# A change to a kernel

A Trainium2 kernel in Tile. Each change is traced through the code before it is run; then its result is given, and at the end why.

## The inputs

From the reference program:

~~~python
kernel_name = 'mk_recurrent_d1_jaxref_r4_78e0d2'
~~~

The reference program's inputs, by name, type and shape:

~~~text
L0_attn_x: float32 [8, 512, 512]
L0_attn_Wq: float32 [512, 512]
L0_attn_Wk: float32 [512, 512]
L0_attn_Wv: float32 [512, 512]
L0_attn_Wo: float32 [512, 512]
L0_attn_Wg1: float32 [512, 32]
L0_attn_Wg2: float32 [32, 512]
L0_attn_norm_weight: float32 [512]
L0_ffn_gate_w: float32 [16, 512]
L0_ffn_Wg: float32 [16, 512, 128]
L0_ffn_Wu: float32 [16, 512, 128]
L0_ffn_Wd: float32 [16, 128, 512]
L0_ffn_sWg: float32 [512, 128]
L0_ffn_sWu: float32 [512, 128]
L0_ffn_sWd: float32 [128, 512]
L0_ffn_shared_gate_w: float32 [512, 1]
~~~

## The kernel

This version passes the check below.

~~~python
from contextlib import ExitStack, contextmanager, nullcontext
import numpy as np
import concourse.bass as bass
import concourse.tile as tile
from concourse import mybir
from concourse._compat import with_exitstack
from concourse.ap import dram_disjoint_views
F32 = mybir.dt.float32
F16 = mybir.dt.float16
I32 = mybir.dt.int32
U32 = mybir.dt.uint32
AF = mybir.ActivationFunctionType
ALU = mybir.AluOpType
AX = mybir.AxisListType
P = 128
B, N, D = 8, 512, 512
H, HD = 16, 32
G, HG = 4, 4
C = 128
NC = N // C
NT = B * NC
KC = D // P
E, F, TOPK = 16, 128, 4
EA = E + 1
RK = HD
Q = 32
LN_EPS, RMS_EPS = 1e-5, 1e-6
BASE = 10000.0
NB = (B * N * TOPK + E * (P - 1)) // P
WE = KC * 2 * F + D
TMP = 4
FIRST = 2
NBQ = -(-NB // 4)
BURST = 16
SWAP = [(i + HD // 2) % HD for i in range(HD)]
def shape_constants():
    f = np.float32
    c = {}
    lam = -(f(2.0) ** (f(-8.0) * (np.arange(H, dtype=f) + f(1.0)) / f(H))).astype(f)
    i = np.arange(C, dtype=f)
    diff = i[None, :] - i[:, None]
    dec = np.exp(lam[None, :, None] * np.maximum(diff, f(0.0))[:, None, :])
    c["dmask"] = np.where(diff[:, None, :] >= 0, dec, f(0.0))
    dq = np.exp(lam[:, None] * (i[None, :] + f(1.0)))
    c["dq"] = np.repeat(dq.reshape(G, HG, 1, C), HD, axis=2).reshape(G, P, C).transpose(1, 0, 2)
    c["dk"] = np.exp(lam[None, :] * (f(C) - f(1.0) - i[:, None]))
    lc = np.exp(lam * f(C))
    c["lamc"] = np.repeat(lc.reshape(G, HG, 1), HD, axis=2).reshape(G, P).T
    half = HD // 2
    theta = (f(BASE) ** (f(-2.0) * np.arange(half, dtype=f) / f(HD))).astype(f)
    ang = (np.arange(N, dtype=f)[None, :] * theta[:, None]).astype(f)
    c["cos"] = np.tile(np.cos(ang), (2 * HG, 1))
    c["sin"] = np.tile(np.concatenate([-np.sin(ang), np.sin(ang)], axis=0), (HG, 1))
    c["ident"] = np.eye(P)
    sel = np.zeros((P, H - HG + Q))
    exp = np.zeros((H, G, P))
    for g in range(G):
        for j in range(HG):
            sel[j * HD : (j + 1) * HD, H - HG + j] = 1.0 / HD
            exp[g * HG + j, g, j * HD : (j + 1) * HD] = 1.0
    c["sel"] = sel
    c["four"] = np.tile(np.eye(Q), (P // Q, P // Q))
    c["fold"] = np.tile(np.eye(Q)[:, :EA], (P // Q, 1))
    c["tri"] = np.triu(np.ones((P, P)), 1)
    c["iota_e"] = np.tile(np.arange(E), (P, 1))
    c["reset"] = np.tile((np.arange(NT) > 0)[None], (P, E)).reshape(P, E * NT)
    out = {k: np.ascontiguousarray(v.reshape(P, -1), dtype=f) for k, v in c.items()}
    out["exp"] = exp.reshape(H, D).astype(f)
    out["iota_b"] = (np.arange(P, dtype=f)[:, None] // Q * NBQ + np.arange(NBQ, dtype=f)).astype(f)
    out["count"] = np.tile(np.repeat(np.arange(NB), BURST), (P, 1)).astype(np.float16)
    out["token"] = (
        np.arange(NT)[None, :] * P + np.arange(P)[:, None] - B * N // 2).astype(np.float16)
    return out
@with_exitstack
def tile_block(ctx: ExitStack, tc: tile.TileContext, a: dict, out: bass.AP):
    nc = tc.nc
    PSUM = bass.MemoryType.PSUM
    x = a["x"]
    dram = ctx.enter_context(tc.tile_pool(name="dram", bufs=1, space=bass.MemoryType.DRAM))
    const = ctx.enter_context(tc.tile_pool(name="const", bufs=1))
    pp = ctx.enter_context(tc.tile_pool(name="pp", bufs=1, space=PSUM))
    def bank(tag, name):
        return pp.tile([P, 512], F32, tag=tag, name=name, bufs={"a": 4, "k": 1, "m": 1, "d": 2}[tag])
    xn_d = dram.tile([B * N, D + E], F32, name="xn_d", tag="xn_d")
    xT_d = [dram.tile([P, KC * N], F32, name=f"xT_d{b}", tag=f"xT_d{b}") for b in range(B)]
    sh_d = [dram.tile([N, D], F32, name=f"sh_d{b}", tag=f"sh_d{b}") for b in range(B)]
    s_d = [dram.tile([N, D], F32, name=f"s_d{b}", tag=f"s_d{b}") for b in range(FIRST)]
    y_d = dram.tile([NB * P, D], F32, name="y_d", tag="y_d")
    def load(pool, name, shape, dt=F32):
        t = pool.tile(shape, dt, tag=name, name=name, bufs=1)
        flat = t if len(shape) == 2 else t.rearrange(
            "p a b -> p (a b)" if len(shape) == 3 else "p a b c -> p (a b c)")
        nc.sync.dma_start(flat, a[name])
        return t
    def load_w(pool, name):
        t = pool.tile([P, KC, D], F32, tag=name, name=name, bufs=1)
        nc.sync.dma_start(t, a[name].rearrange("(k p) n -> p k n", p=P))
        return t
    eps_ln = const.tile([P, 1], F32, tag="eps_ln", name="eps_ln")
    nc.vector.memset(eps_ln, LN_EPS)
    eps_rms = const.tile([P, 1], F32, tag="eps_rms", name="eps_rms")
    nc.vector.memset(eps_rms, RMS_EPS)
    left = ExitStack()
    right = ExitStack()
    ctx.enter_context(left)
    ctx.enter_context(right)
    att = ctx.enter_context(tc.tile_pool(name="att", bufs=1, side="left"))
    scr1 = left.enter_context(tc.tile_pool(name="scr1", bufs=1, side="left"))
    p1 = right.enter_context(tc.tile_pool(name="p1", bufs=1, side="right"))
    xs_of = {}
    def load_x(b):
        t = p1.tile([P, NC, D], F32, tag="x", name=f"x_{b}", bufs=3)
        nc.sync.dma_start(t, x[b].rearrange("(t p) d -> p t d", p=P))
        xs_of[b] = t
    load_x(0)
    ident = load(const, "ident", [P, P])
    rt_w = load(p1, "rt_w", [P, KC, Q])
    fold = load(p1, "fold", [P, EA])
    load_x(1)
    sw = p1.tile([P, WE], F32, tag="sw", name="sw", bufs=1)
    nc.sync.dma_start(sw, a["experts"][:, E, :])
    iota_e = load(p1, "iota_e", [P, E])
    tri = load(p1, "tri", [P, P])
    reset = load(p1, "reset", [P, E * NT])
    token = load(const, "token", [P, NT], F16)
    iota_b = load(p1, "iota_b", [P, NBQ])
    ones = p1.tile([P, P], F32, tag="ones", name="ones")
    nc.vector.memset(ones, 1.0)
    load_x(2)
    wv = load_w(const, "wv")
    wg1 = load(const, "wg1", [P, KC, Q])
    wg2 = load(const, "wg2", [P, P])
    four = load(const, "four", [P, P])
    wge = load(const, "wge", [P, D])
    wk = load_w(const, "wk")
    cos = load(const, "cos", [P, N])
    sin = load(const, "sin", [P, N])
    wq = load_w(const, "wq")
    dk = load(const, "dk", [P, H])
    lamc = load(const, "lamc", [P, G])
    dq = load(const, "dq", [P, G, C])
    dmask = load(const, "dmask", [P, H, C])
    sel = load(const, "sel", [P, H - HG + Q])
    nw = load(const, "nw", [P, G])
    wo = load_w(const, "wo")
    for g in range(G):
        nc.vector.tensor_scalar(wo[:, g, :], wo[:, g, :], nw[:, g : g + 1], None, ALU.mult)
    w4 = p1.tile([P, NT, TOPK], F32, tag="w4", name="w4")
    posi = const.tile([P, TOPK, NT], I32, tag="posi", name="posi")
    sp = const.tile([P, 2, TOPK * NT], F16, tag="slot", name="sp")
    eoff = const.tile([P, 2, NBQ], I32, tag="eoff", name="eoff")
    def of_block(what, i):
        return eoff[i // NBQ * Q : i // NBQ * Q + 1, what, i % NBQ : i % NBQ + 1]
    idx = p1.tile([P, TOPK, NT], F32, tag="idx", name="idx")
    last_pe = []
    @contextmanager
    def on_pe():
        with tc.issue_after(last_pe[-1]) if last_pe else nullcontext():
            yield
        traced = nc.cur_bb.bb.instructions
        last_pe.append(next(
            i for i in reversed(traced) if i.engine == mybir.EngineType.PE))
    xT_of, xT1_of, plT_of, lg_of, h1_of, sg_of = ({} for _ in range(6))
    oh = p1.tile([P, TOPK, E, NT], F32, tag="oh", name="oh")
    mask = p1.tile([P, E, NT], F32, tag="mask", name="mask")
    def norm(b):
        xs = xs_of[b]
        mv = p1.tile([P, NC, 2], F32, tag="mv", name=f"mv_{b}", bufs=2)
        for t in range(NC):
            st = p1.tile([P, 6], F32, tag="st", name=f"st_{b}_{t}", bufs=4)
            nc.vector.bn_stats(st, xs[:, t, :])
            nc.vector.bn_aggr(mv[:, t, :], st)
        rstd = p1.tile([P, NC], F32, tag="rstd", name=f"rstd_{b}", bufs=2)
        nc.scalar.activation(rstd, mv[:, :, 1], AF.Sqrt, bias=eps_ln, scale=1.0)
        nc.vector.reciprocal(rstd, rstd)
        for t in range(NC):
            nc.vector.tensor_scalar(
                xs[:, t, :], xs[:, t, :], mv[:, t, 0:1], rstd[:, t : t + 1],
                ALU.subtract, ALU.mult)
        nc.sync.dma_start(
            xn_d[b * N : (b + 1) * N, :D].rearrange("(t p) d -> p t d", p=P), xs)
    def turn(b):
        xs = xs_of.pop(b)
        if b:
            xT = p1.tile([P, KC, N], F32, tag="xT1", name=f"xT1_{b}", bufs=2)
        else:
            xT = xT_of[b] = att.tile([P, KC, N], F32, tag="xT", name=f"xT_{b}", bufs=1)
        xT1_of[b] = xT
        for k in range(KC):
            ps = bank("a", f"psT_{b}_{k}")
            with on_pe():
                for t in range(NC):
                    nc.tensor.transpose(
                        ps[:, t * P : (t + 1) * P], xs[:, t, k * P : (k + 1) * P], ident)
            nc.scalar.copy(xT[:, k, :], ps)
        if b:
            nc.sync.dma_start(xT_d[b], xT.rearrange("p k n -> p (k n)"))
    def route_1(b):
        plT = bank("a", f"plT_{b}")
        with on_pe():
            for k in range(KC):
                nc.tensor.matmul(
                    plT[k * Q : (k + 1) * Q, :], lhsT=rt_w[:, k, :], rhs=xT1_of[b][:, k, :],
                    start=True, stop=True)
        lT = p1.tile([P, N], F32, tag="lT", name=f"lT_{b}", bufs=1)
        nc.vector.tensor_copy(lT, plT)
        plT_of[b] = lT
    def route_2(b):
        lT = plT_of.pop(b)
        pl = bank("a", f"pl_{b}")
        with on_pe():
            for t in range(NC):
                nc.tensor.matmul(
                    pl[:, t * EA : (t + 1) * EA], lhsT=lT[:, t * P : (t + 1) * P], rhs=fold,
                    start=True, stop=True)
        lg = p1.tile([P, NC, EA], F32, tag="lg", name=f"lg_{b}", bufs=2)
        nc.vector.tensor_copy(lg.rearrange("p t e -> p (t e)"), pl[:, : NC * EA])
        sg = p1.tile([P, NC], F32, tag="sg", name=f"sg_{b}", bufs=2)
        nc.scalar.activation(sg, lg[:, :, E], AF.Sigmoid)
        sg_of[b] = sg
        mx = p1.tile([P, NC, 8], F32, tag="mx", name=f"mx_{b}", bufs=2)
        ix = p1.tile([P, NC, 8], U32, tag="ix", name=f"ix_{b}", bufs=2)
        for t in range(NC):
            nc.vector.max(mx[:, t, :], lg[:, t, :E])
            nc.vector.max_index(ix[:, t, :], mx[:, t, :], lg[:, t, :E])
        bt = slice(b * NC, (b + 1) * NC)
        nc.vector.tensor_copy(
            idx[:, :, bt].rearrange("p r t -> p t r"), ix[:, :, :TOPK])
        e4 = p1.tile([P, NC, TOPK], F32, tag="e4", name=f"e4_{b}", bufs=2)
        nc.vector.tensor_tensor(
            e4, mx[:, :, :TOPK], mx[:, :, 0:1].to_broadcast([P, NC, TOPK]), ALU.subtract)
        nc.scalar.activation(e4, e4, AF.Exp)
        den = p1.tile([P, NC], F32, tag="den", name=f"den_{b}", bufs=2)
        nc.vector.tensor_reduce(den, e4, axis=AX.X, op=ALU.add)
        nc.vector.reciprocal(den, den)
        nc.vector.tensor_tensor(
            w4[:, bt, :], e4, den.unsqueeze(2).to_broadcast([P, NC, TOPK]), ALU.mult)
        for q in range(TOPK):
            nc.vector.tensor_tensor(
                oh[:, q, :, bt], idx[:, q, bt].unsqueeze(1).to_broadcast([P, E, NC]),
                iota_e.unsqueeze(2).to_broadcast([P, E, NC]), ALU.is_equal)
        for q in range(1, TOPK):
            nc.vector.tensor_tensor(
                mask[:, :, bt], mask[:, :, bt] if q > 1 else oh[:, 0, :, bt], oh[:, q, :, bt],
                ALU.add)
    def share_1(b):
        pg = bank("m", f"pg_{b}")
        pu = bank("d", f"pu_{b}")
        for ps, o in ((pg, 0), (pu, F)):
            with on_pe():
                for k in range(KC):
                    nc.tensor.matmul(
                        ps, lhsT=sw[:, k * 2 * F + o : k * 2 * F + o + F],
                        rhs=xT1_of[b][:, k, :], start=(k == 0), stop=(k == KC - 1))
        sl = p1.tile([P, N], F32, tag="sl", name=f"sl_{b}", bufs=2)
        nc.scalar.activation(sl, pg, AF.Silu)
        h = p1.tile([P, N], F32, tag="h1", name=f"h1_{b}", bufs=2)
        nc.vector.tensor_tensor(h, sl, pu, ALU.mult)
        h1_of[b] = h
    def share_2(b):
        h, sg = h1_of.pop(b), sg_of.pop(b)
        xT1_of.pop(b)
        sh = p1.tile([P, NC, D], F32, tag="sh1", name=f"sh1_{b}", bufs=2)
        for t in range(NC):
            py = bank("m" if t % 2 else "d", f"pys_{b}_{t}")
            with on_pe():
                nc.tensor.matmul(
                    py, lhsT=h[:, t * P : (t + 1) * P], rhs=sw[:, KC * 2 * F :],
                    start=True, stop=True)
            if t % 2:
                nc.vector.tensor_scalar(sh[:, t, :], py, sg[:, t : t + 1], None, ALU.mult)
            else:
                nc.scalar.activation(sh[:, t, :], py, AF.Copy, scale=sg[:, t : t + 1])
        nc.sync.dma_start(sh_d[b].rearrange("(t p) d -> p t d", p=P), sh)
    def sort():
        wt = p1.tile([P, NT, E], F32, tag="h1", name="wt", bufs=2)
        wr = p1.tile([P, NT, E], F32, tag="sl", name="wr", bufs=2)
        for r in range(TOPK):
            nc.gpsimd.tensor_tensor(
                wr if r else wt, oh[:, r].rearrange("p e t -> p t e"),
                w4[:, :, r : r + 1].to_broadcast([P, NT, E]), ALU.mult)
            if r:
                nc.gpsimd.tensor_tensor(wt, wt, wr, ALU.add)
        nc.sync.dma_start(xn_d[:, D:].rearrange("(t p) e -> p t e", p=P), wt)
        mf = mask.rearrange("p e t -> p (e t)")
        before = bank("a", "before")
        total = bank("a", "total")
        with on_pe():
            nc.tensor.matmul(total, lhsT=ones, rhs=mf, start=True, stop=True)
            nc.tensor.matmul(before, lhsT=tri, rhs=mf, start=True, stop=True)
        incl = p1.tile([P, E, NT], F32, tag="incl", name="incl")
        fl = incl.rearrange("p e t -> p (e t)")
        nc.vector.tensor_tensor_scan(fl, reset, total, 0.0, ALU.mult, ALU.add)
        ci = p1.tile([P, E], I32, tag="ci", name="ci")
        nc.vector.tensor_scalar(ci, incl[:, :, NT - 1], float(P - 1), None, ALU.add)
        nc.vector.tensor_scalar(ci, ci, 7, None, ALU.logical_shift_right)
        nb = p1.tile([P, E], F32, tag="nb", name="nb")
        nc.vector.tensor_copy(nb, ci)
        end = p1.tile([P, E], F32, tag="end", name="end")
        nc.vector.tensor_tensor_scan(end, ones[:, :E], nb, 0.0, ALU.mult, ALU.add)
        nc.vector.tensor_tensor(nb, end, nb, ALU.subtract)
        nc.vector.tensor_scalar(nb, nb, float(P), None, ALU.mult)
        at = p1.tile([P, E, NT], F32, tag="at", name="at")
        af = at.rearrange("p e t -> p (e t)")
        nc.vector.tensor_tensor(af, fl, total, ALU.subtract)
        nc.vector.tensor_tensor(af, af, before, ALU.add)
        nc.vector.tensor_tensor(at, at, nb.unsqueeze(2).to_broadcast([P, E, NT]), ALU.add)
        oa = p1.tile([P, TOPK, E, NT], F32, tag="x", name="oa", bufs=3)
        for r in range(TOPK):
            nc.vector.tensor_tensor(oa[:, r], oh[:, r], at, ALU.mult)
        pos = p1.tile([P, TOPK, NT], F32, tag="pos", name="pos")
        nc.vector.tensor_reduce(
            pos, oa.rearrange("p r e t -> p r t e"), axis=AX.X, op=ALU.add)
        nc.vector.tensor_copy(posi, pos)
        bl = p1.tile([P, 2, TOPK * NT], I32, tag="bl", name="bl")
        flat = posi.rearrange("p r t -> p (r t)")
        nc.vector.tensor_scalar(bl[:, 0], flat, P - 1, None, ALU.bitwise_and)
        nc.vector.tensor_scalar(bl[:, 1], flat, 7, None, ALU.logical_shift_right)
        nc.vector.tensor_copy(sp, bl)
        cm = p1.tile([P, NBQ, E], F32, tag="cm", name="cm")
        nc.vector.tensor_tensor(
            cm, end.unsqueeze(1).to_broadcast([P, NBQ, E]),
            iota_b.unsqueeze(2).to_broadcast([P, NBQ, E]), ALU.is_le)
        ef = p1.tile([P, NBQ], F32, tag="ef", name="ef")
        nc.vector.tensor_reduce(ef, cm, axis=AX.X, op=ALU.add)
        nc.vector.tensor_scalar(eoff[:, 0], ef, float(E - 1), float(WE), ALU.min, ALU.mult)
        nc.vector.tensor_scalar(eoff[:, 1], ef, float(E - 1), float(D), ALU.min, ALU.add)
    def table(room):
        acc = room[:, :NB]
        free = [2 * NB]
        half = room.bitcast(F16)
        def part(width):
            free[0] += width * BURST
            return half[:, free[0] - width * BURST : free[0]].rearrange(
                "p (q j) -> p q j", j=BURST)
        count = part(NB)
        nc.sync.dma_start(count.rearrange("p q j -> p (q j)"), a["count"])
        homes = [(part(P), part(NB)) for _ in range(2)]
        for i in range(0, TOPK * NT, BURST):
            place, block = homes[i // BURST % 2]
            lists = slice(i, i + BURST)
            nc.vector.tensor_tensor(
                place, count[:, :P], sp[:, 0, lists].unsqueeze(1).to_broadcast([P, P, BURST]),
                ALU.is_equal)
            nc.vector.tensor_tensor(
                place, place, token[:, i % NT :][:, :BURST].unsqueeze(1).to_broadcast(
                    [P, P, BURST]), ALU.mult)
            nc.vector.tensor_tensor(
                block, count, sp[:, 1, lists].unsqueeze(1).to_broadcast([P, NB, BURST]),
                ALU.is_equal)
            yield
            pn = bank("d", f"pn_{i}")
            with on_pe():
                for j in range(BURST):
                    nc.tensor.matmul(
                        pn[:, :NB], lhsT=place[:, :, j], rhs=block[:, :, j], start=(j == 0),
                        stop=(j == BURST - 1))
            if i:
                nc.vector.tensor_tensor(acc, acc, pn[:, :NB], ALU.add)
            else:
                nc.vector.tensor_copy(acc, pn[:, :NB])
        t = const.tile([P, NB], I32, tag="slot", name="slot")
        nc.vector.tensor_scalar(t, acc, float(B * N // 2), None, ALU.add)
        slots.append(t)
    other = []
    def home(b):
        return other[0] if other and (b - FIRST) % 2 else att
    def load_xT(b):
        xT = home(b).tile([P, KC, N], F32, tag="xT", name=f"xT_{b}", bufs=1)
        nc.sync.dma_start(xT.rearrange("p k n -> p (k n)"), xT_d[b])
        xT_of[b] = xT
    slots = []
    scr = [scr1]
    v_of, on_of, kT_of, qT_of, qd_of, sc_of, st_of, g1_of, rs_of, kd_of = ({} for _ in range(10))
    def value(b, t):
        if t == 0:
            v_of[b] = att.tile([P, NC, D], F32, tag="v", name=f"v_{b}", bufs=2)
        pv = bank("d" if t % 2 else "m", f"pv_{b}_{t}")
        with on_pe():
            for k in range(KC):
                nc.tensor.matmul(
                    pv, lhsT=xT_of[b][:, k, t * P : (t + 1) * P], rhs=wv[:, k, :],
                    start=(k == 0), stop=(k == KC - 1))
        nc.scalar.copy(v_of[b][:, t, :], pv)
    def gate_1(b):
        pg1 = bank("a", f"pg1_{b}")
        with on_pe():
            for k in range(KC):
                nc.tensor.matmul(
                    pg1[k * Q : (k + 1) * Q, :], lhsT=wg1[:, k, :], rhs=xT_of[b][:, k, :],
                    start=True, stop=True)
        g1_of[b] = att.tile([P, N], F32, tag="tmp", name=f"g1_{b}", bufs=TMP)
        nc.vector.tensor_copy(g1_of[b], pg1)
    def gate_2(b):
        pf = bank("a", f"pf_{b}")
        with on_pe():
            nc.tensor.matmul(pf, lhsT=four, rhs=g1_of[b], start=True, stop=True)
        g1_of[b] = att.tile([P, N], F32, tag="tmp", name=f"g2_{b}", bufs=TMP)
        nc.vector.tensor_copy(g1_of[b], pf)
    def gate_3(b):
        on_of[b] = home(b).tile([P, G, N], F32, tag="on", name=f"on_{b}", bufs=1)
        g1 = g1_of.pop(b)
        p2s = [bank("a", f"p2_{b}_{g}") for g in range(G)]
        with on_pe():
            for g in range(G):
                gq = slice(g * Q, (g + 1) * Q)
                nc.tensor.matmul(
                    p2s[g], lhsT=wg2[gq, :], rhs=g1[gq, :], start=True, stop=True)
        for g in range(G):
            nc.scalar.activation(on_of[b][:, g, :], p2s[g], AF.Sigmoid)
    def rotated(b, g, n, w):
        ps = bank("m" if n == "k" else "d", f"p{n}_{b}_{g}")
        with on_pe():
            for k in range(KC):
                nc.tensor.matmul(
                    ps, lhsT=w[:, k, g * P : (g + 1) * P], rhs=xT_of[b][:, k, :],
                    start=(k == 0), stop=(k == KC - 1))
        s = att.tile([P, N], F32, tag="tmp", name=f"s{n}_{b}_{g}", bufs=TMP)
        nc.scalar.activation(s, ps, AF.Silu)
        w_ = att.tile([P, N], F32, tag="tmp", name=f"sw{n}_{b}_{g}", bufs=TMP)
        nc.vector.stream_shuffle(w_, s, SWAP)
        r = att.tile([P, N], F32, tag=f"{n}T", name=f"{n}T_{b}_{g}", bufs=2)
        nc.vector.tensor_tensor(r, s, cos, ALU.mult)
        nc.vector.tensor_tensor(w_, w_, sin, ALU.mult)
        nc.vector.tensor_tensor(r, r, w_, ALU.add)
        return r
    def key(b, g):
        kT_of[g] = rotated(b, g, "k", wk)
    def query(b, g):
        qT_of[g] = rotated(b, g, "q", wq)
    def by_token(b, g):
        pk = bank("k", f"pk_{b}_{g}")
        with on_pe():
            for c in range(NC - 1):
                nc.tensor.transpose(
                    pk[:, c * P : (c + 1) * P], kT_of[g][:, c * C : (c + 1) * C], ident)
        kd = scr[0].tile([P, NC - 1, HG, HD], F32, tag="kd", name=f"kd_{b}_{g}")
        nc.vector.tensor_tensor(
            kd, pk[:, : (NC - 1) * P].rearrange("p (c h d) -> p c h d", c=NC - 1, d=HD),
            dk[:, g * HG : (g + 1) * HG].unsqueeze(1).unsqueeze(3).to_broadcast(
                [P, NC - 1, HG, HD]), ALU.mult)
        kd_of[g] = pk[:, (NC - 1) * P :], kd
    def scores(b, g):
        pkv, kd = kd_of.pop(g)
        with on_pe():
            for c in range(NC - 1):
                for j in range(HG):
                    h = g * HG + j
                    nc.tensor.matmul(
                        pkv[j * HD : (j + 1) * HD, c * HD : (c + 1) * HD], lhsT=kd[:, c, j, :],
                        rhs=v_of[b][:, c, h * HD : (h + 1) * HD], start=True, stop=True)
        kT, qT = kT_of.pop(g), qT_of.pop(g)
        sc_of[g] = []
        pss = [bank("a", f"ps_{b}_{g}_{j}") for j in range(HG)]
        with on_pe():
            for c in range(NC):
                cs = slice(c * C, (c + 1) * C)
                for j in range(HG):
                    hs = slice(j * HD, (j + 1) * HD)
                    nc.tensor.matmul(
                        pss[j][:, cs], lhsT=kT[hs, cs], rhs=qT[hs, cs], start=True, stop=True)
        st = scr[0].tile([P, NC - 1, HD], F32, tag="state", name=f"state_{b}_{g}")
        nc.vector.tensor_copy(st[:, 0], pkv[:, :HD])
        for c in range(1, NC - 1):
            nc.vector.scalar_tensor_tensor(
                st[:, c], st[:, c - 1], lamc[:, g : g + 1], pkv[:, c * HD : (c + 1) * HD],
                ALU.mult, ALU.add)
        st_of[g] = st
        qd = scr[0].tile([P, NC - 1, C], F32, tag="qd", name=f"qd_{b}_{g}")
        nc.vector.tensor_tensor(
            qd, qT[:, C:].rearrange("p (c t) -> p c t", t=C),
            dq[:, g].unsqueeze(1).to_broadcast([P, NC - 1, C]), ALU.mult)
        qd_of[g] = qd
        for j in range(HG):
            s = scr[0].tile([P, NC, C], F32, tag="sc", name=f"sc_{b}_{g}_{j}", bufs=4)
            nc.vector.tensor_tensor(
                s, pss[j].rearrange("p (c t) -> p c t", t=C),
                dmask[:, g * HG + j].unsqueeze(1).to_broadcast([P, NC, C]), ALU.mult)
            sc_of[g].append(s)
    def output(b, g):
        po = bank("d", f"po_{b}_{g}")
        st, qd, sc = st_of.pop(g), qd_of.pop(g), sc_of.pop(g)
        with on_pe():
            for c in range(1, NC):
                for j in range(HG):
                    hs = slice(j * HD, (j + 1) * HD)
                    nc.tensor.matmul(
                        po[hs, c * C : (c + 1) * C], lhsT=st[hs, c - 1, :], rhs=qd[hs, c - 1, :],
                        start=(c == 1), stop=False)
            for c in range(NC):
                for j in range(HG):
                    h = g * HG + j
                    nc.tensor.matmul(
                        po[j * HD : (j + 1) * HD, c * C : (c + 1) * C],
                        lhsT=v_of[b][:, c, h * HD : (h + 1) * HD],
                        rhs=sc[j][:, c], start=False, stop=(c == NC - 1))
        nc.vector.tensor_tensor(on_of[b][:, g, :], po, on_of[b][:, g, :], ALU.mult)
    def squares(b):
        pr = bank("a", f"pr_{b}")
        for g in range(G):
            sq = scr[0].tile([P, N], F32, tag="sc", name=f"sq_{b}_{g}", bufs=4)
            nc.scalar.activation(sq, on_of[b][:, g, :], AF.Square)
            with on_pe():
                for c in range(NC):
                    nc.tensor.matmul(
                        pr[c * Q : (c + 1) * Q, :C], lhsT=sel[:, H - HG - g * HG :][:, :Q],
                        rhs=sq[:, c * C : (c + 1) * C], start=(g == 0), stop=(g == G - 1))
        rs = att.tile([P, C], F32, tag="tmp", name=f"rs_{b}", bufs=TMP)
        nc.scalar.activation(rs, pr[:, :C], AF.Sqrt, bias=eps_rms, scale=1.0)
        nc.vector.reciprocal(rs, rs)
        rs_of[b] = rs
    def normed(b):
        pbs = [bank("a", f"pb_{b}_{c}") for c in range(NC)]
        rs = rs_of.pop(b)
        with on_pe():
            for g in range(G):
                for c in range(NC):
                    cq = slice(c * Q, c * Q + H)
                    nc.tensor.matmul(
                        pbs[c][:, g * C : (g + 1) * C], lhsT=wge[cq, g * P : (g + 1) * P],
                        rhs=rs[cq, :], start=True, stop=True)
        for c in range(NC):
            oc = on_of[b][:, :, c * C : (c + 1) * C]
            nc.vector.tensor_tensor(
                oc, oc, pbs[c].rearrange("p (g t) -> p g t", t=C), ALU.mult)
    def project(b, t):
        pw = bank("d", f"pw_{b}_{t}")
        with on_pe():
            for g in range(G):
                nc.tensor.matmul(
                    pw, lhsT=on_of[b][:, g, t * P : (t + 1) * P], rhs=wo[:, g, :],
                    start=(g == 0), stop=(g == G - 1))
        return pw
    def enter(b, step=lambda: None):
        key(b, 0)
        step()
        query(b, 0)
        step()
        key(b, 1)
        step()
        by_token(b, 0)
        query(b, 1)
        step()
    def sequence(b, step, projected, before=None, defer=False):
        n = b + 1 if b + 1 < B else None
        ahead = n is not None and n != FIRST
        def project_tiles(q, ts):
            if q is not None:
                for t in ts:
                    projected(q, t, project(q, t))
                if NC - 1 in ts:
                    on_of.pop(q)
        fill = ([0], [1], [2], [3], [], [], [], []) if n is not None else (
            [], [], [], [0], [1], [], [2], [3])
        for g in range(G):
            scores(b, g)
            step()
            if g + 2 < G:
                key(b, g + 2)
            elif n is not None:
                value(n, 2 * (g - 2))
            if g + 1 < G:
                by_token(b, g + 1)
            project_tiles(before, fill[2 * g])
            step()
            if g + 2 < G:
                query(b, g + 2)
                if g + 3 == G and n is not None and n not in xT_of:
                    load_xT(n)
            elif n is not None and defer:
                (gate_1, gate_2)[g - 2](n)
            if g + 2 == G and n is not None:
                value(n, 1)
            project_tiles(before, fill[2 * g + 1])
            output(b, g)
            step()
        if n is not None:
            if defer:
                gate_3(n)
            value(n, 3)
        v_of.pop(b)
        squares(b)
        step()
        if ahead:
            key(n, 0)
            query(n, 0)
        normed(b)
        step()
        if ahead:
            key(n, 1)
            by_token(n, 0)
            query(n, 1)
        if not defer:
            gates = [gate_1, gate_2, gate_3] if n is not None else []
            for half in ([0, 1], [2, 3], []):
                if gates:
                    gates.pop(0)(n)
                project_tiles(b, half)
        step()
    def spill(b, t, pw):
        s = att.tile([P, D], F32, tag="tmp", name=f"so_{b}_{t}", bufs=TMP)
        nc.scalar.copy(s, pw)
        nc.sync.dma_start(s_d[b][t * P : (t + 1) * P, :], s)
    def first():
        for b in range(B):
            if b + 3 < B:
                load_x(b + 3)
            if b + 2 < B:
                norm(b + 2)
            if b + 1 < B:
                turn(b + 1)
                yield
            route_1(b)
            yield
            share_1(b)
            yield
            route_2(b)
            yield
            share_2(b)
            yield
        yield
        sort()
    norm(0)
    norm(1)
    turn(0)
    pieces = first()
    for _ in range(5):
        next(pieces)
    given = 0
    def along():
        nonlocal given
        given += 5
        while given >= 3:
            given -= 3
            next(pieces, None)
    for t in range(NC):
        value(0, t)
        along()
    gate_1(0)
    gate_2(0)
    gate_3(0)
    along()
    enter(0, along)
    sequence(0, along, spill)
    for _ in pieces:
        pass
    right.close()
    exps = right.enter_context(
        tc.tile_pool(name="exps", bufs=1, side="right", reuse_waits="tile"))
    wexp = exps.tile([P, EA - 1, WE], F32, tag="wexp", name="wexp")
    wflat = wexp.rearrange("p e w -> p (e w)")
    LATE = 4
    for e in range(E - LATE):
        nc.sync.dma_start(wexp[:, e, :], a["experts"][:, e, :])
    filling = table(wflat[:, (E - LATE) * WE :])
    for b in range(1, FIRST):
        at_step = iter(range(99))
        sequence(b, lambda: next(filling, None) if next(at_step) > 1 else None, spill)
    for _ in filling:
        pass
    slot = slots[0]
    for e in range(E - LATE, E):
        nc.sync.dma_start(wexp[:, e, :], a["experts"][:, e, :])
    left.close()
    blkp = left.enter_context(
        tc.tile_pool(name="blkp", bufs=1, side="left", reuse_waits="tile"))
    xg_of, xt_of, off_of, h_of, hT_of, done, gone = {}, {}, {}, {}, {}, [], []
    def gather(i):
        xg = blkp.tile([P, D + E], F32, tag="xg", name=f"xg_{i}", bufs=5)
        nc.gpsimd.indirect_dma_start(
            out=xg, out_offset=None, in_=xn_d,
            in_offset=bass.IndirectOffsetOnAxis(ap=slot[:, i : i + 1], axis=0))
        xg_of[i] = xg
    def transpose_x(i):
        with tc.issue_after(done[-1]) if done else nullcontext():
            _, (off_of[i],) = nc.values_load_multi_w_load_instructions(
                of_block(0, i), engines=[mybir.EngineType.PE], min_val=0,
                max_val=(E - 1) * WE, bass_reorder=False,
                skip_runtime_bounds_check_because="sort() takes the minimum with the last place")
        xg = xg_of[i]
        pt = bank("a", f"pt_{i}")
        for k in range(KC):
            nc.tensor.transpose(
                pt[:, k * P : (k + 1) * P], xg[:, k * P : (k + 1) * P], ident)
        xt = att.tile([P, KC, P], F32, tag="qT" if i % 2 else "kT", name=f"xt_{i}", bufs=2)
        nc.scalar.copy(xt.rearrange("p k t -> p (k t)"), pt)
        xt_of[i] = xt
    def gate_up(i):
        off = off_of[i]
        xt = xt_of.pop(i)
        pg = bank("k" if i % 2 else "m", f"pgu_{i}")
        for k in range(KC):
            nc.tensor.matmul(
                pg[:, : 2 * F], lhsT=xt[:, k, :], rhs=wflat[:, bass.ds(off + k * 2 * F, 2 * F)],
                start=(k == 0), stop=(k == KC - 1))
        sl = blkp.tile([P, F], F32, tag="sl", name=f"slb_{i}")
        nc.scalar.activation(sl, pg[:, :F], AF.Silu)
        nc.vector.tensor_tensor(sl, sl, pg[:, F : 2 * F], ALU.mult)
        h_of[i] = sl
    def transpose_h(i):
        ph = bank("a", f"ph_{i}")
        done.append(nc.tensor.transpose(ph[:, :P], h_of.pop(i), ident).ins)
        hT = blkp.tile([F, P], F32, tag="hT", name=f"hT_{i}")
        nc.vector.tensor_copy(hT, ph[:, :P])
        hT_of[i] = hT
    def down(i):
        py = bank("d", f"py_{i}")
        nc.tensor.matmul(
            py, lhsT=hT_of.pop(i), rhs=wflat[:, bass.ds(off_of.pop(i) + KC * 2 * F, D)],
            start=True, stop=True)
        with tc.issue_after(gone[-1]) if gone else nullcontext():
            _, (at,) = nc.values_load_multi_w_load_instructions(
                of_block(1, i), engines=[mybir.EngineType.DVE], min_val=D,
                max_val=D + E - 1, bass_reorder=False,
                skip_runtime_bounds_check_because="sort() takes the minimum with the last place")
        y = att.tile([P, D], F32, tag="tmp", name=f"y_{i}", bufs=TMP)
        gone.append(nc.vector.tensor_scalar(
            y, py, xg_of.pop(i)[:, bass.ds(at, 1)], None, ALU.mult).ins)
        nc.sync.dma_start(y_d[i * P : (i + 1) * P, :], y)
    for i in range(3):
        gather(i)
    for i in range(2):
        transpose_x(i)
    for i in range(NB + 1):
        if i < NB:
            gate_up(i)
        if i + 2 < NB:
            transpose_x(i + 2)
        if i + 3 < NB:
            gather(i + 3)
        if i:
            down(i - 1)
        if i < NB:
            transpose_h(i)
    left.close()
    right.close()
    scr2 = left.enter_context(
        tc.tile_pool(name="scr2", bufs=1, side="left", reuse_waits="tile"))
    comb = right.enter_context(
        tc.tile_pool(name="comb", bufs=1, side="right", reuse_waits="tile"))
    def behind(engine):
        return tc.issue_after(next(
            i for i in reversed(nc.cur_bb.bb.instructions) if i.engine == engine))
    POOL, DVE, ACT = (
        mybir.EngineType.Pool, mybir.EngineType.DVE, mybir.EngineType.Activation)
    def mixture(b, t):
        g = b * NC + t
        m = comb.tile([P, D], F32, tag="m", name=f"m_{b}_{t}", bufs=12)
        nc.sync.dma_start(m, sh_d[b][t * P : (t + 1) * P, :])
        s = None
        if b < FIRST:
            s = comb.tile([P, D], F32, tag="s", name=f"s_{b}_{t}", bufs=4)
            nc.sync.dma_start(s, s_d[b][t * P : (t + 1) * P, :])
        ys = []
        for r in range(TOPK):
            yg = comb.tile([P, D], F32, tag="yg", name=f"yg_{b}_{t}_{r}", bufs=14)
            with behind(POOL):
                nc.gpsimd.indirect_dma_start(
                    out=yg, out_offset=None, in_=y_d,
                    in_offset=bass.IndirectOffsetOnAxis(ap=posi[:, r, g : g + 1], axis=0))
            ys.append(yg)
            yield
        with behind(POOL):
            nc.gpsimd.tensor_tensor(ys[0], ys[0], ys[1], ALU.add)
        yield
        with behind(POOL):
            nc.gpsimd.tensor_tensor(ys[2], ys[2], ys[3], ALU.add)
        with behind(DVE):
            nc.vector.tensor_tensor(m, m, ys[0], ALU.add)
        yield
        with behind(DVE):
            nc.vector.tensor_tensor(m, m, ys[2], ALU.add)
        yield
        with behind(ACT):
            nc.scalar.activation(m, m, AF.Silu)
        yield
        if s is not None:
            last(b, t, m, s)
        else:
            m_of[b, t] = m
    def last(b, t, m, s):
        xo = comb.tile([P, D], F32, tag="xo", name=f"xo_{b}_{t}", bufs=4)
        nc.sync.dma_start(xo, x[b, t * P : (t + 1) * P, :])
        with behind(DVE):
            nc.vector.tensor_tensor(m, m, s, ALU.mult)
        with behind(POOL):
            nc.gpsimd.tensor_tensor(xo, xo, m, ALU.add)
        nc.sync.dma_start(out[b, t * P : (t + 1) * P, :], xo)
    m_of, active, steps = {}, [], [0, 0]
    waiting = [(q, t) for q in range(FIRST) for t in range(NC)]
    tiles = []
    for b in range(FIRST, B):
        tiles += [(b, t) for t in range(NC)]
        share = -(-len(waiting) // (B - b))
        tiles += waiting[:share]
        waiting = waiting[share:]
    def advance():
        if steps[1] < len(tiles) and steps[0] * 5 >= steps[1] * 12:
            active.append(mixture(*tiles[steps[1]]))
            steps[1] += 1
        steps[0] += 1
        order = active[:]
        while order:
            f = order.pop(0)
            if next(f, f) is f:
                active.remove(f)
            order.reverse()
    def finish(b, t, pw):
        while (b, t) not in m_of:
            advance()
        last(b, t, m_of.pop((b, t)), pw)
    scr[0] = scr2
    other.append(comb)
    enter(FIRST)
    for b in range(FIRST, B):
        if b + 1 < B:
            load_xT(b + 1)
        sequence(b, advance, finish, b - 1 if b > FIRST else None, b + 1 < B)
    while active or steps[1] < len(tiles):
        advance()
    right.close()
    left.close()
def kernel(
    L0_attn_x, L0_attn_Wq, L0_attn_Wk, L0_attn_Wv, L0_attn_Wo, L0_attn_Wg1, L0_attn_Wg2,
    L0_attn_norm_weight, L0_ffn_gate_w, L0_ffn_Wg, L0_ffn_Wu, L0_ffn_Wd, L0_ffn_sWg, L0_ffn_sWu,
    L0_ffn_sWd, L0_ffn_shared_gate_w,
):
    import concourse.bacc as bacc
    from concourse.bass_utils import run_bass_kernel_spmd
    def arr(v):
        return np.asarray(v)
    def by_rows(w):
        w = arr(w)
        lead = w.shape[:-2]
        return np.moveaxis(w.reshape(*lead, KC, P, F), -3, -2)
    def side_by_side(g, u, d):
        gu = np.concatenate([by_rows(g), by_rows(u)], axis=-1)
        return np.concatenate([gu.reshape(*gu.shape[:-2], KC * 2 * F), arr(d)], axis=-1)
    routed = side_by_side(L0_ffn_Wg, L0_ffn_Wu, L0_ffn_Wd)
    shared = side_by_side(L0_ffn_sWg, L0_ffn_sWu, L0_ffn_sWd)
    experts = np.concatenate([routed, shared[None]], axis=0).transpose(1, 0, 2)
    rt = np.zeros((D, Q), dtype=np.float32)
    rt[:, :E] = arr(L0_ffn_gate_w).T
    rt[:, E:EA] = arr(L0_ffn_shared_gate_w)
    given = {
        "x": arr(L0_attn_x), "wq": arr(L0_attn_Wq), "wk": arr(L0_attn_Wk), "wv": arr(L0_attn_Wv),
        "wo": arr(L0_attn_Wo),
        "nw": arr(L0_attn_norm_weight).reshape(G, P).T,
        "rt_w": rt.reshape(KC, P, Q).transpose(1, 0, 2).reshape(P, KC * Q),
        "experts": experts,
        **shape_constants(),
    }
    given["wg1"] = arr(L0_attn_Wg1).reshape(KC, P, RK).transpose(1, 0, 2).reshape(P, KC * RK)
    given["wg2"] = arr(L0_attn_Wg2).reshape(RK, G, P).transpose(1, 0, 2).reshape(G * RK, P)
    wge = np.zeros((P // Q, Q, D), dtype=np.float32)
    wge[:, :H] = given.pop("exp")
    given["wge"] = wge.reshape(P, D)
    nc = bacc.Bacc("TRN2", target_bir_lowering=False, num_devices=1)
    arrays, aps = {}, {}
    for name, v in given.items():
        v = np.ascontiguousarray(v)
        arrays[f"in_{name}"] = v
        aps[name] = nc.dram_tensor(
            f"in_{name}", v.shape, mybir.dt.from_np(v.dtype), kind="ExternalInput").ap()
    out = nc.dram_tensor("out_0", (B, N, D), F32, kind="ExternalOutput").ap()
    with tile.TileContext(nc) as tc:
        tile_block(tc, aps, out)
    r = run_bass_kernel_spmd(nc, [arrays], core_ids=[0])
    return r.results[0]["out_0"]
~~~

## The check

Each version is built for the chip and then run in the instruction-level simulator with its race detector on. The run must end, and the outputs must be finite and agree with the reference within bounds. A version can fail by a data race, a semaphore race, a deadlock, NaN or inf, wrong values, a read of memory that it has not written, or a refusal by the build. The simulator fills memory that was never written with NaN and refuses most reads of bytes that still belong to an earlier tile. Tile gives a tile its slot at its first write; tiles of one tag take their slots in the order in which the code first writes them, while other ready work may be reordered; a deadlock over slots is found when the kernel is built. The race detector takes semaphore waits and drains, with what follows from them, as order. Queue order serves between TensorE's matmuls and transposes, except in the row-tile case below; on another engine it does not order a compute instruction's write after an earlier compute instruction's read, whatever the distance. It also counts as data races, when nothing orders them, two engines on one PSUM bank and 32-partition quadrant, reads included; two matmuls from different row tiles of one tiling mode into one bank and quadrant; and two Pool instructions in which different Q7 cores both read or both write the same 16 partitions, the cores being counted from each operand's start partition. A wait on an engine's compute instruction covers its earlier compute instructions. Most reads of SBUF or PSUM bytes last written under another tensor's name are refused, padding included.

## Change 1, to the kernel above

~~~diff
--- before.py
+++ after.py
@@ -542,22 +542,21 @@
         query(b, 1)
         step()
     def sequence(b, step, projected, before=None, defer=False):
-        n = b + 1 if b + 1 < B else None
-        ahead = n is not None and n != FIRST
+        n = b + 1
+        ahead = n != FIRST
         def project_tiles(q, ts):
             if q is not None:
                 for t in ts:
                     projected(q, t, project(q, t))
                 if NC - 1 in ts:
                     on_of.pop(q)
-        fill = ([0], [1], [2], [3], [], [], [], []) if n is not None else (
-            [], [], [], [0], [1], [], [2], [3])
+        fill = ([0], [1], [2], [3], [], [], [], [])
         for g in range(G):
             scores(b, g)
             step()
             if g + 2 < G:
                 key(b, g + 2)
-            elif n is not None:
+            else:
                 value(n, 2 * (g - 2))
             if g + 1 < G:
                 by_token(b, g + 1)
@@ -565,19 +564,18 @@
             step()
             if g + 2 < G:
                 query(b, g + 2)
-                if g + 3 == G and n is not None and n not in xT_of:
+                if g + 3 == G and n not in xT_of:
                     load_xT(n)
-            elif n is not None and defer:
+            elif defer:
                 (gate_1, gate_2)[g - 2](n)
-            if g + 2 == G and n is not None:
+            if g + 2 == G:
                 value(n, 1)
             project_tiles(before, fill[2 * g + 1])
             output(b, g)
             step()
-        if n is not None:
-            if defer:
-                gate_3(n)
-            value(n, 3)
+        if defer:
+            gate_3(n)
+        value(n, 3)
         v_of.pop(b)
         squares(b)
         step()
@@ -591,11 +589,82 @@
             by_token(n, 0)
             query(n, 1)
         if not defer:
-            gates = [gate_1, gate_2, gate_3] if n is not None else []
-            for half in ([0, 1], [2, 3], []):
-                if gates:
-                    gates.pop(0)(n)
+            for gate, half in ((gate_1, [0, 1]), (gate_2, [2, 3]), (gate_3, [])):
+                gate(n)
                 project_tiles(b, half)
+        step()
+    def last_sequence(b, step, projected, before):
+        pbs_of, sums = {}, []
+        def squares_of(g):
+            sq = scr[0].tile([P, N], F32, tag="sc", name=f"sq_{b}_{g}", bufs=4)
+            nc.scalar.activation(sq, on_of[b][:, g, :], AF.Square)
+            pr = bank("k" if g + 1 == G else "a", f"pr_{b}_{g}")
+            with on_pe():
+                for c in range(NC):
+                    nc.tensor.matmul(
+                        pr[c * Q : (c + 1) * Q, :C], lhsT=sel[:, H - HG - g * HG :][:, :Q],
+                        rhs=sq[:, c * C : (c + 1) * C], start=True, stop=True)
+            rs = att.tile([P, C], F32, tag="tmp", name=f"rs_{b}_{g}", bufs=TMP)
+            nc.scalar.activation(rs, pr[:, :C], AF.Sqrt, bias=eps_rms, scale=1.0)
+            nc.vector.reciprocal(rs, rs)
+            rs_of[g] = rs
+        def normed_of(g):
+            rs = rs_of.pop(g)
+            pbs = [bank(tag, f"pb_{b}_{g}_{c}")
+                   for c, tag in enumerate("mddk" if g + 1 == G else "aaaa")]
+            with on_pe():
+                for c in range(NC):
+                    cq = slice(c * Q, c * Q + H)
+                    nc.tensor.matmul(
+                        pbs[c][:, :C], lhsT=wge[cq, g * P : (g + 1) * P], rhs=rs[cq, :],
+                        start=True, stop=True)
+            for c in range(NC):
+                oc = on_of[b][:, g, c * C : (c + 1) * C]
+                nc.vector.tensor_tensor(oc, oc, pbs[c][:, :C], ALU.mult)
+        def add_up(t, groups):
+            if t == len(sums):
+                sums.append(bank("a", f"pw_{b}_{t}"))
+            with on_pe():
+                for g in groups:
+                    nc.tensor.matmul(
+                        sums[t], lhsT=on_of[b][:, g, t * P : (t + 1) * P], rhs=wo[:, g, :],
+                        start=(g == 0), stop=(g == G - 1))
+        def project_before(t):
+            projected(before, t, project(before, t))
+        for g in range(G):
+            scores(b, g)
+            step()
+            if g + 2 < G:
+                key(b, g + 2)
+            if g > 1:
+                project_before(2 * g - 3)
+            if g:
+                squares_of(g - 1)
+            if g + 1 < G:
+                by_token(b, g + 1)
+            step()
+            if g + 2 < G:
+                query(b, g + 2)
+            if g in (1, 2):
+                project_before(2 * g - 2)
+                normed_of(g - 1)
+            output(b, g)
+            step()
+        add_up(0, (0, 1))
+        normed_of(G - 2)
+        add_up(1, (0, 1))
+        squares_of(G - 1)
+        step()
+        add_up(2, (0, 1))
+        add_up(0, (2,))
+        add_up(1, (2,))
+        normed_of(G - 1)
+        step()
+        add_up(3, (0, 1, 2))
+        add_up(2, (2,))
+        for t in range(NC):
+            add_up(t, (3,))
+            projected(b, t, sums[t])
         step()
     def spill(b, t, pw):
         s = att.tile([P, D], F32, tag="tmp", name=f"so_{b}_{t}", bufs=TMP)
@@ -783,19 +852,22 @@
         nc.sync.dma_start(xo, x[b, t * P : (t + 1) * P, :])
         with behind(DVE):
             nc.vector.tensor_tensor(m, m, s, ALU.mult)
-        with behind(POOL):
-            nc.gpsimd.tensor_tensor(xo, xo, m, ALU.add)
+        if b + 1 == B and t % 2:
+            with behind(DVE):
+                nc.vector.tensor_tensor(xo, xo, m, ALU.add)
+        else:
+            with behind(POOL):
+                nc.gpsimd.tensor_tensor(xo, xo, m, ALU.add)
         nc.sync.dma_start(out[b, t * P : (t + 1) * P, :], xo)
     m_of, active, steps = {}, [], [0, 0]
     waiting = [(q, t) for q in range(FIRST) for t in range(NC)]
     tiles = []
     for b in range(FIRST, B):
         tiles += [(b, t) for t in range(NC)]
-        share = -(-len(waiting) // (B - b))
-        tiles += waiting[:share]
-        waiting = waiting[share:]
+        tiles += waiting[:2]
+        waiting = waiting[2:]
     def advance():
-        if steps[1] < len(tiles) and steps[0] * 5 >= steps[1] * 12:
+        if steps[1] < len(tiles) and steps[0] * 10 >= steps[1] * 21:
             active.append(mixture(*tiles[steps[1]]))
             steps[1] += 1
         steps[0] += 1
@@ -815,7 +887,9 @@
     for b in range(FIRST, B):
         if b + 1 < B:
             load_xT(b + 1)
-        sequence(b, advance, finish, b - 1 if b > FIRST else None, b + 1 < B)
+            sequence(b, advance, finish, b - 1 if b > FIRST else None, True)
+        else:
+            last_sequence(b, advance, finish, b - 1)
     while active or steps[1] < len(tiles):
         advance()
     right.close()
~~~

### Trace

1. The diff, hunk by hunk.
 - `sequence`: the `n is None` branches go. It now always looks ahead to `b + 1`. The same tiles and banks are used for b below 7.
 - New `last_sequence(b, ...)` for b = 7. It has per-group `squares_of` (tag "sc" in `scr[0]`, bank "a" or "k", tag "tmp"), `normed_of` (banks "aaaa" or "mddk"), `add_up` (four "a" banks in `sums`), and `project_before` (bank "d").
 - `last`: for b = 7 and odd t the final add moves from Pool to DVE.
 - `tiles`: the share becomes a fixed 2 per sequence. `advance` paces by 10/21 instead of 5/12.
 - Driver loop: `sequence` runs for b = 2..6 with defer True, and `last_sequence` for b = 7 with before = 6.

2. `sequence` for b = 0..6. Here n = b + 1 is at most 7, so every removed `n is not None` test was true. `defer` is True for b = 2..6, as `b + 1 < B` gave. The calls for b = 0 and 1 keep defer False and take the three gates with halves [0,1], [2,3], []. The unrolled pairs match the old pops, so nothing changes here.

3. Tile list. `waiting` starts with 2 * 4 = 8 entries. The old shares were ceil(8/6) = 2, ceil(6/5) = 2, ceil(4/4) = 1, 1, 1, 1. The new list takes 2, 2, 2, 2, 0, 0. All 8 are consumed and the total is 24 + 8 = 32. `finish` still calls `advance` until (b, t) is in `m_of`, and the (7, t) tiles are in the list, so the Python loop ends.

4. The DVE add in `last`. `xo` and `m` are [P, D] F32 in SBUF, both starting at partition 0, which is legal for DVE. `s` is a PSUM bank and only one PSUM input is used in the multiply before it. Tile sees the accesses to `xo`, so the following DMA waits on the DVE write.

5. Arithmetic of the per-group statistic. For g the `sel` slice starts at column 12 - 4g, so its non-zero columns land at 4g + j. The other rows of `pr` are exact zeros, and `rs` there is 1/sqrt(1e-6), about 1000, which is finite. `wge[cq, g * P : (g + 1) * P]` is non-zero only for rows 4g + j (scaled by nothing else), so the 1000s meet zeros. All four quadrants of `pr[:, :C]` are written by c = 0..3. Values agree with the old form.

6. Coverage of groups. `squares_of` runs for 0, 1, 2 in the loop and 3 afterwards. `normed_of` runs for 0 and 1 in the loop, then 2 and 3. `project_before` runs t = 0 at g = 1, t = 1 and 2 at g = 2, and t = 3 at g = 3. `add_up` for t = 0..3 covers g = 0, 1, 2, 3 once each, with start only at g = 0. Each sum owns its bank, so the bits cleared by a first matmul elsewhere do not touch it; the Trainium skill's page on PSUM confines the clearing to the bank of the output and the quadrants written.

7. Banks of tag "a" at the tail. `sums[0]` holds one; `normed_of(2)` needs four with three free. `pb_7_2_3` can take the slot of `pb_7_2_0` after its DVE multiply, which depends only on the c = 0 matmul. Afterwards `sums[1]`, `sums[2]` and `sums[3]` fill the tag, while `normed_of(3)` uses m, d, d, k, so no "a" bank is wanted. No cycle follows from the banks.

8. Tag "tmp" with TMP = 4. At g = 1: key takes s and w_, `rs_7_0` takes one, query takes s and w_. The key pair is released after its DVE work, which does not depend on `rs_7_0`. This closes.

9. Tag "sc" in `scr[0]`, where the question is whether a fifth tile is asked for while four are live. `scores(b, g)` runs `s = scr[0].tile([P, NC, C], F32, tag="sc", ..., bufs=4)` for j = 0..3. The readers of these tiles are only the matmuls in `output(b, g)`, through `rhs=sc[j][:, c]`. In the old code `squares(b)` came after the last `output`, so its `sq` tiles took slots already read out. In `last_sequence` the order for g = 1 is `scores(b, 1)`, then `squares_of(0)`, then `by_token(b, 2)`, `query(b, 3)`, `normed_of(0)`, `output(b, 1)`.

10. Slots by hand.
 - g = 0: sc_7_0_0..3 take slots 0..3. No `squares_of` is called. `output(7, 0)` reads them and they are released.
 - g = 1: sc_7_1_0..3 take all four slots. `squares_of(0)` then has `sq = scr[0].tile([P, N], F32, tag="sc", name=f"sq_{b}_{g}", bufs=4)`, whose first write is the ACT Square. It comes after sc_7_1_3 in the order of first writes, so it cannot overtake and take an earlier free slot. It needs one of sc_7_1_* released, that is, `output(7, 1)` issued.

11. The remaining question is whether the scheduler may move `output(7, 1)` before the Square. Every PE block here is inside `on_pe()`, which does `tc.issue_after(last_pe[-1])` and then appends its own last PE instruction. The matmuls of `squares_of(0)` read `sq` and become the chain's tail. `by_token(7, 2)`, `query(7, 3)`, `project_before(2 * g - 2)`, `normed_of(0)` and `output(7, 1)` each chain behind the previous one. So `output(7, 1)` cannot issue before the matmuls of `sq_7_0`. Those need the Square, the Square needs a slot of tag "sc", and that slot needs `output(7, 1)`. By the same chain `output(7, 1)` also follows `normed_of(0)`, whose matmuls read `rs`, made from `pr` of that same square.

12. Could the slot count be larger in this phase? `scr[0] = scr2`, a pool with bufs=1, and both calls give bufs=4 explicitly. No line raises it. The same meeting recurs at g = 2 and g = 3.

13. Weighing. Values, banks, the DVE add and the list of tiles hold. The slot cycle of tag "sc" at b = 7, g = 1 does not depend on timing, because both the first-write order and the PE chain are fixed. It would be found when the scheduler allocates slots, before any simulation. The forecast is a deadlock at build.

Verdict before the run: it deadlocks (chance of passing: 4 in 100).

### Result

The version deadlocked.

~~~text
DeadlockException: Deadlock detected!
Tile xo_7_0_11602 (needed by I-11603, InstDMACopy from kernel.py::852) is waiting for a slot of tag 'xo' of pool 'comb' (bufs=4); all of that tag's slots are held by xo_6_0_11284, xo_6_1_11382, xo_6_2_11408, xo_6_3_11506.
Tile qd_7_2_11367 (needed by I-11368, InstTensorTensor from kernel.py::470) is waiting for a slot of tag 'qd' of pool 'scr2' (bufs=1); all of that tag's slots are held by qd_7_1_11227.
Tile sq_7_0_11250 (needed by I-11251, InstActivation from kernel.py::600) is waiting for a slot of tag 'sc' of pool 'scr2' (bufs=4); all of that tag's slots are held by sc_7_1_0_11229, sc_7_1_1_11231, sc_7_1_2_11233, sc_7_1_3_11235.
If the tiles on a line above must be live at the same time, raise bufs= for their tag or give some of them another tag.
  line 940, in kernel: with tile.TileContext(nc) as tc:
~~~

## Trying a fix

Steps 10 and 11 hold: sq_7_0_11250 waits on tag 'sc' of scr2, all four slots held by sc_7_1_0_11229 to sc_7_1_3_11235. The 'qd' and 'xo' lines follow from that stalled chain. The square needs storage not held by scores; a tag in scr2 leaves the order intact.

~~~diff
--- before.py
+++ after.py
@@ -597,5 +597,5 @@
         pbs_of, sums = {}, []
         def squares_of(g):
-            sq = scr[0].tile([P, N], F32, tag="sc", name=f"sq_{b}_{g}", bufs=4)
+            sq = scr[0].tile([P, N], F32, tag="sq", name=f"sq_{b}_{g}", bufs=1)
             nc.scalar.activation(sq, on_of[b][:, g, :], AF.Square)
             pr = bank("k" if g + 1 == G else "a", f"pr_{b}_{g}")
~~~

Each square is read by its own matmuls before the next one is made, so one slot closes the cycle. The tag adds 2048 bytes per partition, in scr2 only; const, att, scr2 and comb then come to about 202 KB of some 213 KB. The tightly packed expert phase is untouched. The remaining risk is normed_of(2), which wants four 'a' banks with three free, but its first multiply should release one. Chance of passing: 88 in 100.

The patched version passed the check.

The pass confirms that a slot outside "sc" ends the deadlock and that the memory total fits. It also shows that `normed_of(2)` builds with three free "a" banks. The patched version was not run on a chip. The patch cures the fault and keeps the whole change. It gives up 2048 bytes per partition of `scr2`, and with `bufs=1` each Square waits for the previous square's matmuls. No other place needs mending.

## Why change 1 failed

The rule is the code's slot count and forced PE order, together with Tile's order of first writes within a tag. A tile cannot wait for a slot that is freed only by an instruction that a forced engine order or a data dependence puts behind its own reader. Before the change, `squares(b)` used the same "sc" line safely, because the last `output` preceded it and had already read the score tiles.

On a chip. The build stops while the instructions are being ordered, so no program exists and nothing reaches a chip.

The trace in hindsight. The forecast of the trace was right. Step 11 decided it, resting on the slot order of step 10 and the tile readers of step 9, and these hold. The message bears out the pool that step 12 named. Step 12's recurrence at g = 2 and g = 3 fits the code: `squares_of(1)` and `squares_of(2)` also stand between `scores` and `output`. The failing build does not show it. The patched version supports the closures of steps 3 to 8, since it keeps the lines that they judge and passes. No second fault appeared.

To carry over. When a step is moved between the producer and the consumer of a full set of tiles, count the live tiles of its tag at the new place. Then check whether a forced engine order or a data dependence puts the freeing instruction behind the new tile's first write or its reader.
